# A change to a kernel

A Trainium2 kernel in raw Bass. Each change is traced through the code before it is run; then its result is given, and at the end why.

## The inputs

The reference program's inputs, by name, type and shape:

~~~text
L0_attn_a_hidden_states: float32 [2, 1024, 128]
L0_attn_a_norm_w: float32 [128]
L0_attn_a_W_in: float32 [128, 512]
L0_attn_a_conv_w: float32 [256, 1, 4]
L0_attn_a_W_x: float32 [256, 96]
L0_attn_a_W_dt: float32 [64, 256]
L0_attn_a_b_dt: float32 [256]
L0_attn_a_A_log: float32 [256, 16]
L0_attn_a_D_param: float32 [256]
L0_attn_a_W_out: float32 [256, 128]
L0_attn_b_W_query: float32 [128, 128]
L0_attn_b_W_key: float32 [128, 128]
L0_attn_b_W_value: float32 [128, 128]
L0_ffn_W1: float32 [128, 512]
L0_ffn_b1: float32 [512]
L0_ffn_quantum_phases: float32 [512]
L0_ffn_quantum_weights_real: float32 [512]
L0_ffn_quantum_weights_imag: float32 [512]
L0_ffn_W2: float32 [512, 128]
L0_ffn_b2: float32 [128]
~~~

## The kernel

This version passes the check below. Parts that the changes do not touch are left out, as marked.

~~~python
from contextlib import ExitStack
import numpy as np
import concourse.bass as bass
from concourse import mybir
ALU = mybir.AluOpType
ACT = mybir.ActivationFunctionType
AX_X = mybir.AxisListType.X
F32 = mybir.dt.float32
BF16 = mybir.dt.bfloat16
P = 128
BATCH, SEQ, D = 2, 1024, 128
TILES = SEQ // P
E, NST, RANK, KCONV = 256, 16, 64, 4
EH = E // P
F = 512
FC = F // P
CH = 512
NCH = SEQ // CH
TPC = CH // P
B_ROWS, C_ROWS, LOW_ROWS = (0, 64, 96), 32, 96
SLOTS = 4
STEPS = NST * EH
NPT = 4
# ... lines 24 to 41 left out
ALONE = (
    [("x_in", 0)] + convolved(0, 0) + [("taps", 0), ("x_out", 0, 1), ("x_out", 0, 0), ("softplus_tables", 0)]
    + [("norm_rest", 0), ("xdb", 0), ("xdb_out", 0), ("dt", 0, 0), ("dt", 0, 1), ("softplus", 0)]
    + [("b3_high", 0), ("b3_rest", 0), ("b3_mid", 0), ("b3_low", 0), ("du", 0)]
)
BESIDE = [
# ... lines 48 to 56 left out
    [("softplus", 1), ("norm", 1, 5), ("b3_rest", 1), ("turn", 3), ("x", 2, 0, 0)],
    [("du", 1), ("b3_mid", 1), ("turned", 3), ("x", 2, 0, 1)],
# ... lines 59 to 65 left out
    [("x_out", 3, 1), ("silu", 2), ("x1", 1)],
    [],
    [("xdb", 2)],
    [("xdb_out", 2), ("xdb", 3)],
    [("xdb_out", 3), ("b3_high", 2), ("dt", 2, 0), ("dt", 2, 1)],
    [("dt", 3, 0), ("b3_rest", 2)],
    [("softplus", 2), ("b3_mid", 2)],
    [("b3_low", 2)],
    [("z", 2, 0), ("z", 2, 1), ("b3_high", 3)],
    outs("z", 2) + [("z", 3, 0), ("du", 2)],
    [("z", 3, 1), ("half_turn", 0)],
    outs("z", 3) + [("half_turned", 0)],
    [],
    [],
]
HALVES = [("norm2", 0, 0), ("norm2", 0, 1), ("norm3", 0, 0), ("norm3", 0, 1), ("norm4", 0, 0), ("norm2", 1, 0),
          ("norm2", 1, 1), ("norm4", 0, 1), ("norm3", 1, 0), ("norm3", 1, 1), ("norm4", 1, 0), ("norm4", 1, 1)]
GROUPS = [h for h in HALVES if h[0] != "norm3"]
ROOTS_FIRST = 5
HT = TILES // 2
KEY = (4, 7, 10, 14, 17, 21, 24, 27)
PROJECT = 20
Y_OF_U = ((2, 3), (2, 3), (6, 9), (3, 7))
def key_tile_at(m, after):
    return KEY.index(m - after) if m - after in KEY else None
MIDWAY = {17: [("x", 3, 1, 1)], 24: [("dt", 3, 1)]}
NORM_PARTS = 3
for _p in range(NORM_PARTS):
    BESIDE[24].append(("half_norm", 0, _p))
def side_use(step):
    name, k = step[:2]
    if name == "half_turn":
        return [("half", k, 1)]
    if name in ("turn", "xdb"):
        return [(name, k, 1)]
    if name == "x_in":
        return [("x1", k, 1)]
    if name in ("z", "dt") or name == "x" and step[3] == 0:
        return [(f"{name}{step[2]}", k, 1)]
    return []
SIDE_USES = (
    sum((side_use(s) for s in TURN_FIRST + ALONE), [])
    + sum((side_use(s) for n in range(NST + 4) for s in MIDWAY.get(n, []) + BESIDE[n]), []) + [("out", 0, 1)]
    + sum((side_use(s) for n in range(NST + 4, 2 * NST) for s in MIDWAY.get(n, []) + BESIDE[n]), []) + [("out", 1, 1)]
    + [("half", 1, 1), ("half", 2, 1), ("qkv", (0, 0), 3), ("half", 3, 1), ("qkv", (0, 1), 3), ("out", 2, 1),
       ("half", 4, 1), ("half", 5, 1), ("out", 3, 1), ("half", 6, 1), ("half", 7, 1),
       ("half", 8, 1), ("qkv", (1, 0), 3), ("half", 9, 1), ("qkv", (1, 1), 3), ("half", 10, 1), ("half", 11, 1)]
# ... lines 113 to 118 stand in the diff
    for _i in range(_n):
        _bank = FIXED.get((_s, _b), SIDE + (BANK[-1] - SIDE + 1) % 3 if BANK else SIDE)
        BEFORE.append(len(BANK) - BANK[::-1].index(_bank) if _bank in BANK else 0)
        BANK.append(_bank)
    DONE[_s, _b] = len(BANK)
def build(nc, hidden, norm_w, w_in, conv_w, w_x, w_dt, b_dt, a_log, d_param, w_out,
          w_q, w_k, w_v, w1, b1, phases, q_real, q_imag, w2, b2, out):
    with ExitStack() as ctx:
        def sb(name, shape, dt=F32):
            return ctx.enter_context(nc.sbuf_tensor(name, shape, dt))
        def sem(name):
            return ctx.enter_context(nc.semaphore(name))
        x_tok = sb("x_tok", [P, BATCH * TILES, D])
# ... lines 132 to 138 stand in the diff
        w1_sb = sb("w1_sb", [P, F])
        w2_sb = sb("w2_sb", [P, FC, D])
# ... lines 141 to 157 stand in the diff
        trig = sb("trig", [P, 8, FC])
# ... lines 159 to 169 stand in the diff
        var_ln = sb("var_ln", [P, TILES])
        minus_half = sb("minus_half", [P, TILES])
        minus_one = sb("minus_one", [P, TILES])
        shift = sb("shift", [P, TILES])
        rstd = sb("rstd", [P, TILES])
        rstd2 = sb("rstd2", [P, TILES])
        one_rstd = sb("one_rstd", [P, TILES])
        minus_mean_rstd = sb("minus_mean_rstd", [P, TILES])
        u = sb("u", [P, BATCH, EH, SEQ])
        zs = sb("zs", [P, BATCH, EH, SEQ])
        delta = sb("delta", [P, BATCH, EH, SEQ])
        du = sb("du", [P, BATCH, EH, SEQ])
        xdb = sb("xdb", [P, SEQ])
        ebuf = sb("ebuf", [P, SEQ])
        sbuf_ = sb("sbuf_", [P, EH, SEQ])
        s2buf = sb("s2buf", [P, EH, SEQ])
# ... lines 186 to 192 stand in the diff
        rsum = sb("rsum", [P, 2])
        mx = sb("mx", [P, 2])
# ... lines 195 to 200 stand in the diff
        part = whole
        jbuf, sn, act_sb = as_slots(zs[:, 0, :, :]), as_slots(delta[:, 0, :, :]), as_slots(u[:, 0, :, :])
        pm = jbuf[:, :, :].rearrange("p (a s) t -> p a (s t)", a=2)
        pT = sn[:, :, :].rearrange("p (a s) (i d) -> p a (s i) d", a=2, d=P)
        vt = ebuf[:, :].rearrange("p (i d) -> p i d", d=D)
        def qT(b):
            return du[:, b, 0, :]
        def kT(b):
            return du[:, b, 1, :]
        bc_dram = nc.dram_tensor("bc_scratch", [BATCH, 2 * NST, SEQ], F32, kind="Internal").ap()
        ps = ctx.enter_context(nc.psum_tensor("ps", [P, 8, CH], F32))
        x_loaded = [sem(f"x_loaded{b}") for b in range(BATCH)]
        mamba_w_loaded = sem("mamba_w_loaded")
        x_rest_loaded = sem("x_rest_loaded")
        win_loaded = sem("win_loaded")
        wx_loaded = sem("wx_loaded")
        conv_w_loaded = sem("conv_w_loaded")
        taps_loaded = sem("taps_loaded")
        theta_loaded = sem("theta_loaded")
        sel_made = sem("sel_made")
        convolved_alone = sem("convolved_alone")
        small_w_loaded = sem("small_w_loaded")
        late_w_loaded = sem("late_w_loaded")
        consts_made = sem("consts_made")
        wproj_ready = sem("wproj_ready")
        wdt_cleared = sem("wdt_cleared")
        pool_chain = sem("pool_chain")
        act_chain = sem("act_chain")
        dve_chain = sem("dve_chain")
        win_scaled = sem("win_scaled")
        diag_ready = sem("diag_ready")
        trig_args = sem("trig_args")
        trig_done = sem("trig_done")
        a_exp = sem("a_exp")
        a_ready = sem("a_ready")
        side_filled = sem("side_filled")
        side_copied = sem("side_copied")
        xn_ready = sem("xn_ready")
        x1_ready = sem("x1_ready")
        x1_scales = sem("x1_scales")
        mamba_added = sem("mamba_added")
        var_ready = sem("var_ready")
        root_ready = sem("root_ready")
        wconv_ready = sem("wconv_ready")
        u_ready = sem("u_ready")
        z_ready = sem("z_ready")
        b3_high = sem("b3_high")
        b3_rest_ready = sem("b3_rest_ready")
        b3_mid_ready = sem("b3_mid_ready")
        b3_ready = sem("b3_ready")
        du_ready = sem("du_ready")
        c_stored = sem("c_stored")
        c_loaded = sem("c_loaded")
        dA_ready = sem("dA_ready")
# ... lines 255 to 260 stand in the diff
        y_added = sem("y_added")
        y2_ready = sem("y2_ready")
        hid_in_psum = sem("hid_in_psum")
        part_ready = sem("part_ready")
        turns_ready = sem("turns_ready")
        whole_ready = sem("whole_ready")
        sin_ready = sem("sin_ready")
        q_ready = sem("q_ready")
        act_ready = sem("act_ready")
        act_used = sem("act_used")
        out_read = sem("out_read")
        scores_ready = sem("scores_ready")
        mx_ready = sem("mx_ready")
        negm_ready = sem("negm_ready")
        probs_ready = sem("probs_ready")
        rinv_ready = sem("rinv_ready")
        pT_in_psum = sem("pT_in_psum")
        pT_low = sem("pT_low")
        pT_high = sem("pT_high")
        attn_out = sem("attn_out")
        attn_added = sem("attn_added")
        x_final = sem("x_final")
        stored = sem("stored")
        class Chain:
            def __init__(self, eng, s):
                self.eng, self.s, self.n = eng, s, 0
            def add(self, ins):
                ins.then_inc(self.s, 1)
                self.n += 1
            def wait(self):
                self.eng.wait_ge(self.s, self.n)
            def link(self, ins):
                self.add(ins)
                self.wait()
        def is0(v):
            return isinstance(v, int) and v == 0
        x_dram = hidden.rearrange("b (t p) d -> b p t d", p=P)
        out_dram = out.rearrange("b (t p) d -> b p t d", p=P)
        def x_of(b):
            return x_tok[:, b * TILES:(b + 1) * TILES, :]
        def half_of(b, h):
            return x_of(b)[:, h * HT:(h + 1) * HT, :]
        def flat(ap):
            return ap.rearrange("p a t -> p (a t)")
        def cols(k):
            return slice(k % NCH * CH, (k % NCH + 1) * CH)
        def b3_full(k):
            return xdb[:, cols(k)]
        def xT_of(b):
            return xnT[:, b, KCONV - 1:]
        def turned_out(i):
            last = max([-1] + [j for j in range(i) if HALVES[j][2] == HALVES[i][2]])
            return DONE["half", last] if last >= 0 else DONE["turn", NCH + HALVES[i][2]]
        win_v = win_sb[:, :].rearrange("k (s p c) -> k s c p", s=2, c=EH)
        wconv_v = wconv[:, :, :].rearrange("k j (p c) -> k j c p", c=EH)
        wdt_v = wdt_sb[:, :].rearrange("k (p c) -> k c p", c=EH)
        w1_v = w1_sb[:, :].rearrange("k (p c) -> k c p", c=FC)
        convw_v = convw_sb.rearrange("q (p c k) -> q k c p", c=EH, k=KCONV)
        N_WIN, N_SMALL, N_MAMBA, N_LATE = 2, 3, 1 + RANK // NST, 9
        block = ctx.enter_context(nc.Block())
        @block.sync
        def _(sp):
            sp.dma_start(half_of(0, 0), x_dram[0][:, 0:HT, :]).then_inc(x_loaded[0], 16)
            sp.dma_start(theta[:, :], phases.rearrange("(p c) -> p c", c=FC)).then_inc(theta_loaded, 16)
            sp.dma_start(normw_sb[:, :], norm_w.rearrange("(p o) -> p o", o=1)).then_inc(win_loaded, 16)
            sp.dma_start(win_sb[:, :], w_in).then_inc(win_loaded, 16)
            sp.dma_start(convw_sb, conv_w.rearrange("e o k -> (e o k)").partition_broadcast(P)).then_inc(conv_w_loaded, 16)
            sp.dma_start(wx_sb[:, :, :], w_x.rearrange("(p c) r -> p c r", c=EH)).then_inc(wx_loaded, 16)
            sp.dma_start(a_sb[:, :, :], a_log.rearrange("(p c) n -> p c n", c=EH)).then_inc(small_w_loaded, 16)
            sp.dma_start(bdt_sb[:, :], b_dt.rearrange("(p c) -> p c", c=EH)).then_inc(small_w_loaded, 16)
            sp.dma_start(dpar_sb[:, :], d_param.rearrange("(p c) -> p c", c=EH)).then_inc(small_w_loaded, 16)
            sp.dma_start(taps[:, :, :], conv_w.rearrange("(p c) o k -> p c (o k)", c=EH)).then_inc(taps_loaded, 16)
            sp.dma_start(half_of(0, 1), x_dram[0][:, HT:, :]).then_inc(x_rest_loaded, 16)
            sp.wait_ge(wdt_cleared, 1)
            for j in range(RANK // NST):
                sp.dma_start(wdt_sb[32 * j + NST:32 * (j + 1), :], w_dt[j * NST:(j + 1) * NST, :]).then_inc(mamba_w_loaded, 16)
            sp.dma_start(wout_sb[:, :, :], w_out.rearrange("(p c) d -> p c d", c=EH)).then_inc(mamba_w_loaded, 16)
            sp.dma_start(x_of(1), x_dram[1]).then_inc(x_loaded[1], 16)
            for dst, src in ((b1_sb, b1), (wr_sb, q_real), (wi_sb, q_imag)):
                sp.dma_start(dst[:, :], src.rearrange("(p c) -> p c", c=FC)).then_inc(late_w_loaded, 16)
            sp.dma_start(b2_sb[:, :], b2.partition_broadcast(P)).then_inc(late_w_loaded, 16)
            sp.dma_start(w1_sb[:, :], w1).then_inc(late_w_loaded, 16)
            sp.dma_start(w2_sb[:, :, :], w2.rearrange("(p c) d -> p c d", c=FC)).then_inc(late_w_loaded, 16)
            for dst, src in ((wq_sb, w_q), (wk_sb, w_k), (wv_sb, w_v)):
                sp.dma_start(dst[:, :], src).then_inc(late_w_loaded, 16)
            for q in range(BATCH * NCH):
                b, c = q // NCH, q % NCH
                sp.wait_ge(side_copied, DONE["xdb", q])
                sp.dma_start(bc_dram[b, NST:, c * CH:(c + 1) * CH], xdb[C_ROWS:C_ROWS + NST, cols(q)]).then_inc(c_stored, 16)
                sp.dma_start(bc_dram[b, 0:NST, c * CH:(c + 1) * CH], xdb[0:NST, cols(q)]).then_inc(c_stored, 16)
                sp.wait_ge(c_stored, 32 * (q + 1))
# ... lines 352 to 360 stand in the diff
                    sp.dma_start(c_all[:, 2 * g:2 * g + 2, :], src).then_inc(c_loaded, 16)
                    sp.wait_ge(c_loaded, 16 * (q * NST // 2 + g + 1))
            finals = [g for g in GROUPS if g[0] == "norm4"]
            for i, (_, b, h) in enumerate(finals):
                sp.wait_ge(x_final, i + 1)
                sp.dma_start(out_dram[b][:, h * HT:(h + 1) * HT, :], half_of(b, h)).then_inc(stored, 16)
            sp.wait_ge(stored, 16 * len(finals))
        @block.gpsimd
        def _(pool):
            chain = Chain(pool, pool_chain)
            g = nc.gpsimd
            g.memset(to_whole[:, :], ROUND).then_inc(pool_chain, 1)
            chain.n += 1
            chain.link(g.memset(ident[:, :], 0.0))
            g.affine_select(out=ident[:, :], in_=ident[:, :], compare_op=ALU.not_equal, fill=1.0, base=0,
                            pattern=[[-1, P]], channel_multiplier=1).then_inc(consts_made, 1)
            chain.link(g.memset(minus_half[:, :], -0.5))
            chain.link(g.memset(minus_one[:, :], -1.0))
            g.memset(wdt_sb[:, :], 0.0).then_inc(wdt_cleared, 1)
            def selected(row):
                return ident[:, row:row + NST]
            pool.wait_ge(consts_made, 1)
            g.tensor_tensor(sel[:, :], selected(B_ROWS[0]), selected(B_ROWS[1]), ALU.add).then_inc(sel_made, 1)
            pool.wait_ge(sel_made, 1)
            g.tensor_tensor(sel[:, :], sel[:, :], selected(B_ROWS[2]), ALU.add).then_inc(sel_made, 1)
            pool.wait_ge(sel_made, 2)
            g.tensor_copy(bsel[:, :, :], sel[:, :].unsqueeze(2).to_broadcast([P, NST, P])).then_inc(consts_made, 1)
            def root(n):
                if n < ROOTS_FIRST:
                    lo, hi = ((0, HT), (HT, TILES), (0, TILES), (0, TILES), (0, TILES))[n]
                    src, dst = (var_ln, rstd) if n in (2, 4) else (var_eps, rstd2)
                else:
                    h = HALVES[n - ROOTS_FIRST][2]
                    lo, hi, src, dst = h * HT, (h + 1) * HT, var_eps, rstd
                pool.wait_ge(var_ready, n + 1)
                g.tensor_tensor(dst[:, lo:hi], src[:, lo:hi], minus_half[:, lo:hi], ALU.pow).then_inc(root_ready, 1)
            def normalise(i):
                _, b, h = HALVES[i]
                lo, hi = h * HT, (h + 1) * HT
                root(ROOTS_FIRST + i)
                pool.wait_ge(root_ready, ROOTS_FIRST + i + 1)
                chain.link(g.tensor_tensor(shift[:, lo:hi], mv[:, lo:hi, 0], rstd[:, lo:hi], ALU.mult))
                chain.link(g.tensor_tensor(shift[:, lo:hi], shift[:, lo:hi], minus_one[:, lo:hi], ALU.mult))
                pool.wait_ge(side_filled, turned_out(i))
                for t in range(lo, hi):
                    ins = g.tensor_scalar(xn[:, t, :], x_of(b)[:, t, :], rstd[:, t:t + 1], shift[:, t:t + 1], ALU.mult, ALU.add)
                ins.then_inc(xn_ready, 1)
            root(0)
            pool.wait_ge(wx_loaded, 16)
            for row in B_ROWS:
                g.tensor_copy(wproj[:, :, row:row + NST], wx_sb[:, :, RANK:RANK + NST])
            g.tensor_copy(wproj[:, :, C_ROWS:C_ROWS + NST], wx_sb[:, :, RANK + NST:])
            for j in range(RANK // NST):
                ins = g.tensor_copy(wproj[:, :, 32 * j + NST:32 * (j + 1)], wx_sb[:, :, j * NST:(j + 1) * NST])
            ins.then_inc(wproj_ready, 1)
            root(1)
            root(2)
            def products(q, i, r):
                k = i * (2 * NPT) + (q * STEPS + 2 * r)
                c_row = flat(c_all[:, bass.ds(i * NPT + r, 1), :])
                for h in range(EH):
                    if h == 0 and r % 2 == 0:
                        pool.wait_ge(c_loaded, i * 32 + (16 * (q * NST // 2 + r // 2 + 1)))
                    pool.wait_ge(h_ready, k + (h + 1))
                    if not (q == 0 and is0(i) and r < 2):
                        pool.wait_ge(y_added, k + (h + 1 - SLOTS))
                    if not isinstance(i, int):
# ... lines 428 to 438 stand in the diff
                    root(k)
                elif name == "half_norm" and args[0] == NORM_PARTS - 1:
                    normalise(k)
                elif name == "du" and k >= NCH:
                    delta_u(k)
            def delta_u(k):
                b = k // NCH
                pool.wait_ge(side_copied, DONE["dt1", k])
                g.tensor_tensor(du[:, b, :, cols(k)], delta[:, b, :, cols(k)], u[:, b, :, cols(k)], ALU.mult).then_inc(du_ready, 1)
            def beside(n):
                for st in BESIDE[n]:
                    step(*st)
            for q in range(NCH):
                for n in range(NST):
                    products(q, n // NPT, n % NPT)
                    beside(NST * q + n)
            root(ROOTS_FIRST + 1)
            normalise(2)
            normalise(3)
            for m in range(2 * NST):
                products(NCH + m // NST, m % NST // NPT, m % NPT)
                if m == 5:
                    delta_u(NCH + 1)
                if m == 23:
                    normalise(4)
                elif m == 28:
                    normalise(5)
            root(ROOTS_FIRST + 6)
            normalise(7)
            root(ROOTS_FIRST + 8)
            root(ROOTS_FIRST + 9)
            normalise(10)
            root(ROOTS_FIRST + 11)
        @block.scalar
        def _(act):
            chain = Chain(act, act_chain)
            s = nc.scalar
            def exp_tables():
                s.preload_act_table_set("natural_log_exp_and_others")
            def softplus_tables():
                s.preload_act_table_set("softplus")
            def silu_sin_tables():
                s.preload_act_table_set("silu_and_others")
            def copy_out(use, dsts, bias=None, func=None, uses=1, first=0):
                for t, dst in enumerate(dsts):
                    w = FIRST[use] + first + t
                    act.wait_ge(side_filled, w + 1)
                    src = ps[:, BANK[w], :]
                    if func is not None and bias is None:
                        s.activation(dst, src, func).then_inc(side_copied, 1)
                    elif func is not None:
                        s.activation(dst, src, func, bias=bias).then_inc(side_copied, 1)
                    else:
                        s.copy(dst, src).then_inc(side_copied, uses)
            def halves(ap):
                return [ap[:, t * CH:(t + 1) * CH] for t in range(2)]
# ... lines 495 to 497 left out
            def step(name, k, *args):
# ... lines 499 to 503 left out
                elif name in ("x_out", "z_out"):
                    h = args[0]
                    if (name, k, h) == ("x_out", 0, 1):
                        act.wait_ge(convolved_alone, KCONV)
# ... lines 508 to 538 left out
                elif name == "b3_mid" and k:
                    act.wait_ge(b3_rest_ready, k + 1)
                    s.copy(b3[B_ROWS[1]:, b, cols(k)], b3_rest[B_ROWS[1]:, :]).then_inc(b3_mid_ready, 1)
# ... lines 542 to 553 left out
            def decays(q, i, r):
                b, c = q // NCH, q % NCH
                k = i * (2 * NPT) + (q * STEPS + 2 * r)
                for h in range(EH):
                    if not (q == 0 and is0(i) and r == 0):
                        act.wait_ge(h_ready, k + (h - 1))
                    s.activation(ps[:, DA + h, :], delta[:, b, h, c * CH:(c + 1) * CH], ACT.Exp,
                                 scale=a_sb[:, h, bass.ds(i * NPT + r, 1)]).then_inc(dA_ready, 1)
                    if c == 0 and not (is0(i) and r == 0):
                        sl = (2 * r + h - 2) % SLOTS
                        s.copy(state[:, bass.ds(i * (2 * NPT) + (2 * r + h - 2), 1)], hs[:, sl, CH - 1:CH])
            def last_states(q):
                for j in range(STEPS - 2, STEPS):
                    act.wait_ge(h_ready, q * STEPS + j + 1)
                    chain.add(s.copy(state[:, j:j + 1], hs[:, j % SLOTS, CH - 1:CH]))
            def mamba_out(q):
                copy_out(("out", q), [y2[:, 0, :]])
            def ffn(groups, aside):
                units = [FC * g_ + f for g_ in groups for f in range(FC)]
                late = {0: (1, 4), 2: (1,), 6: ()}[groups[0]]
                def turns(U):
                    act.wait_ge(hid_in_psum, U + 1)
                    s.activation(turn[:, U % SLOTS, :], ps[:, UP[(U - units[0]) % 3], :], ACT.Identity, bias=b1_turns[:, U % FC:U % FC + 1],
                                 scale=TENTH_TURN).then_inc(turns_ready, 1)
                def whole_turns(U):
                    act.wait_ge(turns_ready, U + 1)
                    s.activation(whole[:, U % SLOTS, :], turn[:, U % SLOTS, :], ACT.Identity, bias=to_whole[:, :]).then_inc(whole_ready, 1)
                def sine(U):
                    act.wait_ge(part_ready, U + 1)
                    s.activation(sn[:, U % SLOTS, :], part[:, U % SLOTS, :], ACT.Sin, scale=-2 * PI_LO).then_inc(sin_ready, 1)
# ... lines 584 to 627 left out
            for q in range(NCH):
                act.wait_ge(du_ready, q + 1)
                for n in range(NST):
                    decays(q, n // NPT, n % NPT)
# ... lines 632 to 645 left out
            act.wait_ge(q_ready, 2 * FC)
            for m in range(2 * NST):
# ... lines 648 to 650 left out
                decays(q, n // NPT, n % NPT)
# ... lines 652 to 711 left out
        def _(dve):
# ... lines 713 to 719 left out
            def twice_normed(lo, hi):
                chain.wait()
                v_.tensor_scalar(var_eps[:, lo:hi], mv[:, lo:hi, 1], 1.0 + RMS_EPS, RMS_EPS * LN_EPS, ALU.mult, ALU.add).then_inc(var_ready, 1)
# ... lines 723 to 739 left out
            def normalise(b, dst, scale, lo, hi, signal, every):
                for t in range(lo, hi):
                    ins = v_.tensor_scalar(dst[:, t, :], x_of(b)[:, t, :], mv[:, t, 0:1], scale[:, t:t + 1],
                                           ALU.subtract, ALU.mult)
# ... lines 744 to 753 left out
            def norm_step(b, p):
# ... lines 755 to 759 left out
                elif p == 5:
# ... lines 761 to 764 left out
                    v_.scalar_tensor_tensor(minus_mean_rstd[:, :], mv[:, :, 0], -1.0, rstd[:, :], ALU.mult, ALU.mult).then_inc(x1_scales, 1)
# ... lines 766 to 768 left out
            def step(name, k, *args):
                b = k // NCH
                if name == "norm":
                    norm_step(k, *args)
                elif name == "taps":
                    taps_alone()
                elif name == "norm_rest":
                    norm_rest()
                elif name == "coef":
                    coefficients()
                elif name == "half_norm":
                    half_norm(k, args)
                elif name == "x1" and k:
                    dve.wait_ge(x1_scales, k + 1)
                    for t in range(TILES):
                        ins = v_.tensor_scalar(x_of(k)[:, t, :], x_of(k)[:, t, :], one_rstd[:, t:t + 1], minus_mean_rstd[:, t:t + 1],
                                               ALU.mult, ALU.add)
                    ins.then_inc(x1_ready, 1)
                elif name == "b3_high" and k == 0:
                    dve.wait_ge(side_copied, DONE["xdb", k])
                    v_.tensor_copy(b3[:, b, cols(k)], b3_full(k)).then_inc(b3_high, 1)
                elif name == "b3_mid" and k == 0:
                    dve.wait_ge(b3_rest_ready, k + 1)
                    v_.tensor_copy(b3[B_ROWS[1]:, b, cols(k)], b3_rest[B_ROWS[1]:, :]).then_inc(b3_mid_ready, 1)
                elif name == "b3_rest":
                    dve.wait_ge(b3_high, k + 1)
                    if k:
                        dve.wait_ge(b3_ready, k)
                    low = slice(B_ROWS[1], P)
                    v_.tensor_tensor(b3_rest[low, :], b3_full(k)[low, :], b3[low, b, cols(k)], ALU.subtract).then_inc(b3_rest_ready, 1)
                elif name == "b3_low":
                    dve.wait_ge(b3_mid_ready, k + 1)
                    low = b3[LOW_ROWS:, b, cols(k)]
                    v_.tensor_tensor(low, b3_rest[LOW_ROWS:, :], low, ALU.subtract).then_inc(b3_ready, 1)
                elif name == "du" and k < NCH:
                    if k:
                        dve.wait_ge(side_copied, DONE["dt1", k])
                        v_.tensor_tensor(du[:, b, :, cols(k)], delta[:, b, :, cols(k)], u[:, b, :, cols(k)], ALU.mult).then_inc(du_ready, 1)
                        return
                    for h in range(EH):
                        dve.wait_ge(side_copied, DONE[f"dt{h}", k])
                        ins = v_.tensor_tensor(du[:, b, h, cols(k)], delta[:, b, h, cols(k)], u[:, b, h, cols(k)], ALU.mult)
                    ins.then_inc(du_ready, 1)
            def beside(n):
                for st in BESIDE[n]:
                    step(*st)
            def drive(q, i, r):
                b, c = q // NCH, q % NCH
                for h in range(EH):
                    if h == 0:
# ... lines 819 to 835 stand in the diff
                    if not (q == 0 and is0(i) and r < 2):
                        dve.wait_ge(prod_ready, k + (h + 1 - SLOTS))
                    initial = 0.0 if c == 0 else state[:, bass.ds(i * (2 * NPT) + (2 * r + h), 1)]
                    v_.tensor_tensor_scan(hs[:, sl, :], ps[:, DA + h, :], dbu[:, sl, :], initial, ALU.mult, ALU.add)\
                        .then_inc(h_ready, 1)
            def first_drive(q):
                dve.wait_ge(du_ready, q + 1)
                drive(q, 0, 0)
            def scan_state(q, i, r):
                first = (q, i, r) == (0, 0, 0)
                if first:
                    scan(q, i, r)
                if not (isinstance(i, int) and i * NPT + r == NST - 1):
                    drive(q, i + (r + 1) // NPT, (r + 1) % NPT)
                if q % NCH and i * NPT + r == 1:
                    gate(q - 1)
                if not first:
                    scan(q, i, r)
            def gate(q):
                b, c = q // NCH, q % NCH
                dve.wait_ge(y_added, STEPS * (q + 1))
                dve.wait_ge(z_ready, b + 1)
                for h in range(EH):
                    v_.tensor_tensor(y2[:, h, :], ps[:, YY + h, :], zs[:, b, h, c * CH:(c + 1) * CH], ALU.mult).then_inc(y2_ready, 1)
            def add_mamba(q):
                b, c = q // NCH, q % NCH
                dve.wait_ge(x1_ready, b + 1)
                xs = flat(x_of(b)[:, TPC * c:TPC * (c + 1), :])
                if q % NCH:
                    dve.wait_ge(side_filled, DONE["out", q])
                    src = ps[:, BANK[FIRST["out", q]], :]
                else:
                    dve.wait_ge(side_copied, DONE["out", q])
                    src = y2[:, 0, :]
                v_.tensor_tensor(xs, src, xs, ALU.add).then_inc(mamba_added, 1)
                dve.wait_ge(mamba_added, q + 1)
            def half_normalise(i):
                _, b, h = HALVES[i]
                root_known(ROOTS_FIRST + i)
                dve.wait_ge(xn_ready, 2 * BATCH + i)
                dve.wait_ge(side_filled, turned_out(i))
                normalise(b, xn, rstd, h * HT, (h + 1) * HT, xn_ready, HT)
            def ffn(groups, aside):
                units = [FC * g_ + f for g_ in groups for f in range(FC)]
                def minus_part(U):
                    sl = U % SLOTS
                    dve.wait_ge(whole_ready, U + 1)
                    v_.scalar_tensor_tensor(part[:, sl, :], whole[:, sl, :], ROUND, turn[:, sl, :], ALU.subtract, ALU.subtract)\
                        .then_inc(part_ready, 1)
                def quantum(U):
                    sl, f = U % SLOTS, U % FC
                    dve.wait_ge(sin_ready, U + 1)
                    if U >= SLOTS:
                        dve.wait_ge(act_used, U - SLOTS + 1)
                    v_.scalar_tensor_tensor(act_sb[:, sl, :], sn[:, sl, :], coef[:, f:f + 1], ps[:, UP[(U - units[0]) % 3], :], ALU.mult, ALU.add)\
                        .then_inc(q_ready, 1)
                def relu(U):
                    sl, f = U % SLOTS, U % FC
                    dve.wait_ge(q_ready, U + 1)
                    v_.tensor_scalar(act_sb[:, sl, :], act_sb[:, sl, :], b1_sb[:, f:f + 1], 0.0, ALU.add, ALU.max).then_inc(act_ready, 1)
                def add_out(g_):
                    norm, b, h = GROUPS[g_]
                    dve.wait_ge(act_used, FC * (g_ + 1))
# ... lines 899 to 906 left out
                for n in range(n_units + lag):
# ... lines 908 to 919 left out
                    if n >= lag and units[n - lag] % FC == FC - 1:
                        add_out(units[n - lag] // FC)
            def row_max(J, par, bank):
# ... lines 923 to 925 left out
                v_.tensor_scalar(negm[:, par:par + 1], mx[:, par:par + 1], -QK, None, ALU.mult).then_inc(negm_ready, 1)
# ... lines 927 to 931 left out
            def add_attention(J, par, bank):
# ... lines 933 to 935 left out
                v_.scalar_tensor_tensor(xs, ps[:, bank, 0:D], rinv[:, par:par + 1], xs, ALU.mult, ALU.add).then_inc(attn_added, 1)
            v_.memset(xnT[:, :, 0:KCONV - 1], 0.0)
# ... lines 938 to 942 left out
            chain.link(v_.tensor_scalar(kk, theta[:, :], INV_2PI, ROUND, ALU.mult, ALU.add))
            chain.link(v_.tensor_scalar(kk, kk, ROUND, None, ALU.subtract))
            chain.link(v_.scalar_tensor_tensor(r, kk, -C1, theta[:, :], ALU.mult, ALU.add))
            chain.link(v_.scalar_tensor_tensor(r, kk, -C2, r, ALU.mult, ALU.add))
            chain.link(v_.scalar_tensor_tensor(rho[:, :], kk, -C3, r, ALU.mult, ALU.add))
# ... lines 948 to 950 left out
            v_.tensor_scalar(win_sb[:, :], win_sb[:, :], normw_sb[:, :], None, ALU.mult).then_inc(win_scaled, 1)
            dve.wait_ge(conv_w_loaded, 16)
            dve.wait_ge(win_scaled, 1)
            def scaled_taps(h):
                for tap in range(KCONV):
                    v_.tensor_tensor(wconv_v[:, tap, h, :], win_v[:, 0, h, :], convw_v[:, tap, h, :], ALU.mult).then_inc(wconv_ready, 1)
            scaled_taps(0)
            chain.link(v_.tensor_scalar(kk, rho[:, :], np.pi / 2, None, ALU.add))
            chain.link(v_.tensor_scalar(r, kk, np.pi, -TWO_PI, ALU.is_gt, ALU.mult))
            chain.link(v_.tensor_tensor(kk, kk, r, ALU.add))
            chain.add(v_.tensor_scalar(rho_turns[:, :], rho[:, :], INV_2PI, None, ALU.mult))
            chain.add(v_.tensor_scalar(trig[:, 0, :], rho[:, :], PI_LO, -PI_LO, ALU.min, ALU.max))
            v_.tensor_scalar(trig[:, 1, :], kk, PI_LO, -PI_LO, ALU.min, ALU.max).then_inc(trig_args, 1)
            dve.wait_ge(a_exp, 1)
            v_.tensor_scalar(a_sb[:, :, :], a_sb[:, :, :], -1.0, None, ALU.mult).then_inc(a_ready, 1)
            def taps_alone():
                dve.wait_ge(taps_loaded, 16)
                dve.wait_ge(side_filled, DONE["x1", 0])
                src, dst = ps[:, BANK[FIRST["x1", 0]], :], u[:, 0, 1, 0:CH]
                v_.tensor_scalar(dst, src, taps[:, 1, KCONV - 1:KCONV], None, ALU.mult).then_inc(convolved_alone, 1)
                for d in range(1, KCONV):
                    dve.wait_ge(convolved_alone, d)
                    v_.scalar_tensor_tensor(dst[:, d:], src[:, :CH - d], taps[:, 1, KCONV - 1 - d:KCONV - d], dst[:, d:],
                                            ALU.mult, ALU.add).then_inc(convolved_alone, 1)
            def norm_rest():
# ... lines 976 to 985 left out
                for h in range(EH):
                    v_.tensor_scalar(diag_d[:, h, :], ident[:, :], dpar_sb[:, h:h + 1], None, ALU.mult).then_inc(diag_ready, 1)
            def coefficients():
                dve.wait_ge(late_w_loaded, 16 * N_LATE)
                dve.wait_ge(trig_done, 1)
                chain.link(v_.tensor_tensor(trig[:, 6, :], trig[:, 5, :], wr_sb[:, :], ALU.mult))
                chain.link(v_.tensor_tensor(trig[:, 7, :], trig[:, 4, :], wi_sb[:, :], ALU.mult))
                chain.link(v_.tensor_tensor(trig[:, 6, :], trig[:, 6, :], trig[:, 7, :], ALU.add))
                chain.link(v_.tensor_tensor(trig[:, 6, :], trig[:, 6, :], wi_sb[:, :], ALU.mult))
                chain.link(v_.tensor_scalar(coef[:, :], trig[:, 6, :], 0.1, None, ALU.mult))
                chain.link(v_.scalar_tensor_tensor(b1_turns[:, :], b1_sb[:, :], TENTH_TURN, rho_turns[:, :], ALU.mult, ALU.add))
# ... lines 997 to 999 left out
            for q in range(NCH):
                for n in range(NST):
                    scan_state(q, n // NPT, n % NPT)
# ... lines 1003 to 1007 left out
            def aside(n, j):
                if (n, j) == (4, 1):
                    step("b3_rest", 2 * NCH - 1)
# ... lines 1011 to 1024 left out
            for m in range(2 * NST):
                q, n = NCH + m // NST, m % NST
                scan_state(q, n // NPT, n % NPT)
# ... lines 1028 to 1098 left out
        def _(pe):
# ... lines 1100 to 1112 left out
            def step(name, k, *args):
# ... lines 1114 to 1126 left out
                elif name == "x":
                    h, part = args
                    use = (f"x{h}", k)
                    if (k, h, part) == (1, 1, 0):
                        pe.wait_ge(wconv_ready, EH * KCONV)
# ... lines 1132 to 1134 left out
                    for tap in (2 * part, 2 * part + 1):
                        if k == 0 and h == 0:
                            pe.wait_ge(wconv_ready, tap + 1)
                        ins = mm(ps[:, bank, :], wconv_v[:, tap, h, :], xnT[:, b, tap + c * CH:tap + (c + 1) * CH],
                                 start=(tap == 0), stop=(tap == KCONV - 1))
# ... lines 1140 to 1167 left out
            def b_row(q, i, r):
                b, c = q // NCH, q % NCH
                if not (q == 0 and is0(i) and r == 0):
                    pe.wait_ge(dbu_ready, i * (2 * NPT) + (q * STEPS + 2 * r))
                mm(ps[:, BB, :], flat(bsel[:, bass.ds(i * NPT + r, 1), :]), b3[:, b, c * CH:(c + 1) * CH],
                   start=True, stop=True).then_inc(B_ready, 1)
            def y_sum(q, i, r):
                for h in range(EH):
                    pe.wait_ge(prod_ready, i * (2 * NPT) + (q * STEPS + 2 * r + h + 1))
                    mm(ps[:, YY + h, :], ident[:, :], prod[:, (2 * r + h) % SLOTS, :], start=is0(i) and r == 0, stop=True,
                       skip_group_check=True).then_inc(y_added, 1)
            def y_of_u(q, h):
                b, c = q // NCH, q % NCH
                mm(ps[:, YY + h, :], diag_d[:, h, :], u[:, b, h, c * CH:(c + 1) * CH], start=False, stop=True, skip_group_check=True)
            def scan_state(q, i, r):
                state_n = i * NPT + r if isinstance(i, int) else None
# ... lines 1184 to 1190 left out
                if state_n != NST - 2 and state_n != NST - 1:
                    b_row(q, i + (r + 2) // NPT, (r + 2) % NPT)
# ... lines 1193 to 1200 left out
                if state_n in Y_OF_U[q]:
                    y_of_u(q, Y_OF_U[q].index(state_n))
                if state_n != 0:
                    y_sum(q, i - (1 if r == 0 else 0), (r - 1) % NPT)
                elif q % NCH:
                    y_sum(q - 1, NST // NPT - 1, NPT - 1)
            def project_y(q):
                pe.wait_ge(y2_ready, EH * (q + 1))
                if q >= NCH:
                    pe.wait_ge(attn_added, (q - NCH + 1) * NPT)
                bank = side_bank(("out", q), 0)
                for i in range(TPC):
                    for h in range(EH):
                        ins = mm(ps[:, bank, i * D:(i + 1) * D], y2[:, h, i * P:(i + 1) * P], wout_sb[:, h, :],
                                 start=(h == 0), stop=(h == EH - 1), skip_group_check=True)
                ins.then_inc(side_filled, 1)
            def up(U, first):
                _, b, h = GROUPS[U // FC]
                if U >= 3:
                    pe.wait_ge(q_ready, U - 2)
                if U % FC == 0:
                    pe.wait_ge(side_copied, DONE["half", HALVES.index(GROUPS[U // FC])])
                mm(ps[:, UP[(U - first) % 3], :], w1_v[:, U % FC, :], xT_of(b)[:, cols(h)], start=True, stop=True).then_inc(hid_in_psum, 1)
            def ffn(groups, aside, gated=0, split=()):
                units = [FC * g_ + f for g_ in groups for f in range(FC)]
                def down(U):
                    g_, f = U // FC, U % FC
# ... lines 1228 to 1235 left out
                    for i in range(TPC):
                        ins = mm(ps[:, SUM[g_ % 2], i * D:(i + 1) * D], act_sb[:, U % SLOTS, i * P:(i + 1) * P], w2_sb[:, f, :],
                                 start=False, stop=(f == FC - 1), skip_group_check=True)
# ... lines 1239 to 1249 left out
            def qkv(b, h, q=True, k=True, v=True):
                pe.wait_ge(side_copied, DONE["half", HALVES.index(("norm3", b, h))])
# ... lines 1252 to 1262 left out
            def scores(kt, b, bank, halves=(0, 1)):
                for t in halves:
                    ins = mm(ps[:, bank + t, :], kt, qT(b)[:, t * CH:(t + 1) * CH], start=True, stop=True)
# ... lines 1266 to 1289 left out
            for q in range(NCH):
                for n in range(NST):
                    if q and n == NST - 1:
                        pe.wait_ge(late_w_loaded, 16 * N_LATE)
                        pe.wait_ge(dbu_ready, STEPS * NCH)
                        up(0, 0)
                    scan_state(q, n // NPT, n % NPT)
# ... lines 1297 to 1300 left out
            def aside(n, j):
                if (n, j) == (0, 0):
                    y_sum(NCH - 1, NST // NPT - 1, NPT - 1)
# ... lines 1304 to 1309 left out
                elif (n, j) == (8, 0):
                    pe.wait_ge(q_ready, 2 * FC - 1)
# ... lines 1312 to 1315 left out
            for m in range(2 * NST):
                q, n = NCH + m // NST, m % NST
                if m == 2 * NST - 1:
                    pe.wait_ge(dbu_ready, STEPS * NCH * BATCH)
                    up(2 * FC, 2 * FC)
# ... lines 1321 to 1324 left out
                scan_state(q, n // NPT, n % NPT)
# ... lines 1326 to 1353 left out
            def aside(n, j):
                if (n, j) == (0, 0):
                    y_sum(2 * NCH - 1, NST // NPT - 1, NPT - 1)
# ... lines 1357 to 1377 left out
            pe.wait_ge(q_ready, 6 * FC)
# ... lines 1379 to 1388 left out
            for j in range(TILES):
# ... lines 1390 to 1396 left out
                else:
                    up(6 * FC, 6 * FC)
# ... lines 1399 to 1408 left out
def kernel(**inputs):
# ... lines 1410 to 1421 left out
    return tuple(r.results[0][f"out_{i}_dram"] for i in range(len(_OUTS)))[0]
~~~

## The check

Each version is built for the chip and then run in the instruction-level simulator with its race detector on. The run must end, and the outputs must be finite and agree with the reference within bounds. A version can fail by a data race, a semaphore race, a deadlock, NaN or inf, wrong values, a read of memory that it has not written, or a refusal by the build. The simulator fills memory that was never written with NaN and refuses most reads of bytes that still belong to an earlier tile.

## Change 1, to the kernel above

~~~diff
--- before.py
+++ after.py
@@ -113,6 +113,8 @@
 )
 FIRST, DONE = {}, {}
 FIXED = {("out", 2): SIDE + 2, ("half", 4): SIDE + 2, ("half", 10): DA}
+POOL_STATES = tuple(range(NPT - 1, NST, 2))
+B_FIRST = 2
 BANK, BEFORE = [], []
 for _s, _b, _n in SIDE_USES:
     FIRST[_s, _b] = len(BANK)
@@ -132,7 +134,6 @@
         xn = sb("xn", [P, TILES, D])
         xnT = sb("xnT", [P, BATCH, KCONV - 1 + SEQ])
         win_sb = sb("win_sb", [P, 2 * E])
-        wx_sb = sb("wx_sb", [P, EH, RANK + 2 * NST])
         wproj = sb("wproj", [P, EH, P])
         wdt_sb = sb("wdt_sb", [P, E])
         wout_sb = sb("wout_sb", [P, EH, D])
@@ -141,17 +142,14 @@
         wq_sb = sb("wq_sb", [P, D])
         wk_sb = sb("wk_sb", [P, D])
         wv_sb = sb("wv_sb", [P, D])
-        normw_sb = sb("normw_sb", [P, 1])
         wconv = sb("wconv", [P, KCONV, E])
         bdt_sb = sb("bdt_sb", [P, EH])
         dpar_sb = sb("dpar_sb", [P, EH])
         a_sb = sb("a_sb", [P, EH, NST])
         b1_sb = sb("b1_sb", [P, FC])
-        theta = sb("theta", [P, FC])
         wr_sb = sb("wr_sb", [P, FC])
         wi_sb = sb("wi_sb", [P, FC])
         b2_sb = sb("b2_sb", [P, D])
-        rho = sb("rho", [P, FC])
         rho_turns = sb("rho_turns", [P, FC])
         b1_turns = sb("b1_turns", [P, FC])
         to_whole = sb("to_whole", [P, 1])
@@ -159,11 +157,8 @@
         coef = sb("coef", [P, FC])
         ident = sb("ident", [P, P])
         diag_d = sb("diag_d", [P, EH, P])
-        sel = sb("sel", [P, NST])
         bsel = sb("bsel", [P, NST, P], BF16)
         b3 = sb("b3", [P, BATCH, SEQ], BF16)
-        b3_rest = sb("b3_rest", [P, CH])
-        taps = sb("taps", [P, EH, KCONV])
         stats = sb("stats", [P, TILES, 6])
         mv = sb("mv", [P, TILES, 2])
         var_eps = sb("var_eps", [P, TILES])
@@ -186,7 +181,7 @@
         c_all = sb("c_all", [P, NST, CH])
         dbu = sb("dbu", [P, SLOTS, CH])
         hs = sb("hs", [P, SLOTS, CH])
-        b_rows = sb("b_rows", [P, NST // NPT, CH])
+        b_rows = sb("b_rows", [P, len(POOL_STATES), CH])
         prod = sb("prod", [P, SLOTS, CH])
         state = sb("state", [P, STEPS])
         y2 = sb("y2", [P, EH, CH])
@@ -195,6 +190,11 @@
         negm = sb("negm", [P, 2])
         rinv = sb("rinv", [P, 2])
         convw_sb = hs[:, 0:E * KCONV // CH, :].rearrange("p s t -> p (s t)")
+        b3_rest = y2[:, EH - 1, :]
+        wx_sb = c_all[:, NST - 1, 0:EH * (RANK + 2 * NST)].rearrange("p (c r) -> p c r", c=EH)
+        taps = c_all[:, NST - 2, 0:EH * KCONV].rearrange("p (c k) -> p c k", c=EH)
+        sel = c_all[:, NST - 3, 0:NST]
+        theta, rho, normw_sb = c_all[:, NST - 4, 0:FC], c_all[:, NST - 4, FC:2 * FC], c_all[:, NST - 4, 2 * FC:2 * FC + 1]
         def as_slots(t):
             return t.rearrange("p h (s t) -> p (h s) t", t=CH)
         turn, whole = as_slots(sbuf_[:, :, :]), as_slots(s2buf[:, :, :])
@@ -255,6 +255,7 @@
         B_ready = sem("B_ready")
         dbu_ready = sem("dbu_ready")
         b_loaded = sem("b_loaded")
+        b_rest_loaded = sem("b_rest_loaded")
         pool_dbu_ready = sem("pool_dbu_ready")
         h_ready = sem("h_ready")
         prod_ready = sem("prod_ready")
@@ -352,9 +353,12 @@
                 for g in range(NST // 2):
                     if g == (NST // 2 - 1 if q else 1):
                         if q:
-                            sp.wait_ge(pool_dbu_ready, NST // NPT * q)
-                        src = bc_dram[b, NPT - 1:NST:NPT, c * CH:(c + 1) * CH].partition_broadcast(P)
-                        sp.dma_start(b_rows[:, :, :], src).then_inc(b_loaded, 16)
+                            sp.wait_ge(pool_dbu_ready, len(POOL_STATES) * q)
+                        src = bc_dram[b, NPT - 1:NPT + 2 * B_FIRST - 2:2, c * CH:(c + 1) * CH].partition_broadcast(P)
+                        sp.dma_start(b_rows[:, 0:B_FIRST, :], src).then_inc(b_loaded, 16)
+                    if g == (NST // 2 - 1 if q else 2):
+                        src = bc_dram[b, NPT - 1 + 2 * B_FIRST:NST:2, c * CH:(c + 1) * CH].partition_broadcast(P)
+                        sp.dma_start(b_rows[:, B_FIRST:, :], src).then_inc(b_rest_loaded, 16)
                     if q:
                         sp.wait_ge(prod_ready, STEPS * (q - 1) + 4 * (g + 1))
                     src = bc_dram[b, NST + 2 * g:NST + 2 * g + 2, c * CH:(c + 1) * CH].partition_broadcast(P)
@@ -428,11 +432,12 @@
                         pool.nop(nofuse=True)
                     sl = (2 * r + h) % SLOTS
                     g.tensor_tensor(prod[:, sl, :], hs[:, sl, :], c_row, ALU.mult).then_inc(prod_ready, 1)
-                if r == 1:
+                if i * NPT + r + 2 in POOL_STATES:
                     b, c = q // NCH, q % NCH
-                    pool.wait_ge(b_loaded, 16 * (q + 1))
+                    row = POOL_STATES.index(i * NPT + r + 2)
+                    pool.wait_ge(b_loaded if row < B_FIRST else b_rest_loaded, 16 * (q + 1))
                     pool.wait_ge(du_ready, q + 1)
-                    g.tensor_tensor(dbu[:, SLOTS - 1, :], b_rows[:, i, :], du[:, b, 1, c * CH:(c + 1) * CH], ALU.mult)\
+                    g.tensor_tensor(dbu[:, SLOTS - 1, :], b_rows[:, row, :], du[:, b, 1, c * CH:(c + 1) * CH], ALU.mult)\
                         .then_inc(pool_dbu_ready, 1)
             def step(name, k, *args):
                 if name == "root":
@@ -819,17 +824,17 @@
                         dve.wait_ge(B_ready, i * NPT + (q * NST + r + 1))
                     if not (q == 0 and is0(i) and r < 2):
                         dve.wait_ge(h_ready, i * (2 * NPT) + (q * STEPS + 2 * r + h + 1 - SLOTS))
-                    if (r, h) == (NPT - 1, 1):
+                    if i * NPT + r in POOL_STATES and h == 1:
                         continue
                     v_.tensor_tensor(dbu[:, (2 * r + h) % SLOTS, :], ps[:, BB, :], du[:, b, h, c * CH:(c + 1) * CH], ALU.mult)\
-                        .then_inc(dbu_ready, EH if r == NPT - 1 else 1)
+                        .then_inc(dbu_ready, EH if i * NPT + r in POOL_STATES else 1)
             def scan(q, i, r):
                 c = q % NCH
                 k = i * (2 * NPT) + (q * STEPS + 2 * r)
                 for h in range(EH):
                     sl = (2 * r + h) % SLOTS
-                    if (r, h) == (NPT - 1, 1):
-                        dve.wait_ge(pool_dbu_ready, NST // NPT * q + i + 1)
+                    if i * NPT + r in POOL_STATES and h == 1:
+                        dve.wait_ge(pool_dbu_ready, len(POOL_STATES) * q + POOL_STATES.index(i * NPT + r) + 1)
                     else:
                         dve.wait_ge(dbu_ready, k + (h + 1))
                     dve.wait_ge(dA_ready, k + (h + 1))
~~~

### Trace

1. Diff, hunk by hunk.
- Constants: `POOL_STATES` = 3,5,7,9,11,13,15 (7 states), `B_FIRST` = 2.
- Allocations: `wx_sb`, `normw_sb`, `theta`, `rho`, `sel`, `b3_rest`, `taps` lose their own space; `b_rows` grows from 4 to 7 rows.
- Views: `b3_rest` becomes `y2[:, 1, :]`; `wx_sb`, `taps` and `sel` take `c_all` rows 15, 14 and 13; `theta`, `rho`, `normw_sb` share row 12.
- One more semaphore, `b_rest_loaded`.
- SP: the `b_rows` load splits in two, and the wait becomes `len(POOL_STATES) * q`.
- Pool: `dbu` slot 3 is made for every state n+2 in `POOL_STATES`.
- DVE `drive` and `scan`: the condition `r == NPT - 1` becomes membership of `POOL_STATES`.

2. Space, in bytes per partition.
- `x_tok` 8192, `xn` 4096, `xnT` 8216, `win_sb` 2048, `wproj`/`wdt_sb`/`wout_sb` 3072, `w1_sb`+`w2_sb` 4096, wq/wk/wv 1536, `wconv` 4096: 35352.
- Small weights, `trig`, `coef`: 884, giving 36236.
- `ident` 512, `diag_d` 1024, `bsel` 4096, `b3` 4096, stats/mv/var_eps 288, eight 32-byte columns 256: 46508.
- `u`, `zs`, `delta`, `du` 65536; `xdb`, `ebuf` 8192; `sbuf_`, `s2buf` 16384: 136620.
- `c_all` 32768, `dbu` 8192, `hs` 8192, `b_rows` 14336, `prod` 8192, `state` 128, `y2` 4096, four pairs 32: 212556.

The Trainium skill's SBUF page gives about 208 KiB usable after the descriptor scratch. That leaves a few hundred bytes, or fewer if every tensor is padded to 32 bytes (276 of padding). It fits narrowly; small builder constants are not visible.

3. Row indices. `bc_dram[b, NPT - 1:NPT + 2 * B_FIRST - 2:2]` is 3:6:2, rows 3 and 5, into `b_rows[:, 0:2]`. The rest is 7:16:2, rows 7,9,11,13,15, five rows into `b_rows[:, 2:]`. `POOL_STATES.index` gives 3→0, 5→1, 7→2, 15→6. Shapes and contents agree.

4. Does Pool overwrite `dbu` slot 3 before its reader finishes? Odd states have r = 1 or 3, so (2r+1)%4 = 3 always. After `products` of state n, Pool has passed `pool.wait_ge(h_ready, k + (h + 1))` with h=1, which is the scan of state n that read slot 3. First trip n=1: h_ready ≥ 2+2 = 4, then state 3 is written. Middle trip n=7 writes state 9. Last trip n=13 writes state 15. At n=15, 17 is not a member and nothing is written. State 1 of the next chunk is written by DVE, behind `h_ready` ≥ 32q+2+1+1-4 = 32q, the previous chunk's state 15. Slot 3 alternates cleanly.

5. Counts. In a Pool state the h=0 multiply adds `EH` = 2 to `dbu_ready`, so after state n the count is 32q+2(n+1). `scan` waits k+1 for h=0, and k+2 only in non-Pool states. PE's `b_row` waits 2 per earlier state: the sole reader of `BB` in a Pool state is that h=0 multiply, so its completion covers the bank. `pool_dbu_ready` rises by 7 per chunk: state 3 of chunk q waits 7q+1, state 15 waits 7q+7. Consistent.

6. Can the two load semaphores mix chunks? At q≥1 both loads are issued at g=7, after `pool_dbu_ready` ≥ 7q. Each Pool multiply of chunk q-1 had first waited 16q on its own load semaphore: rows 0–1 on `b_loaded`, rows 2–6 on `b_rest_loaded`. So both loads had landed and been consumed. One DMA per semaphore is in flight. At q=0 the loads stand at g=1 and g=2 with no wait on products.

7. Is there a new cycle between Pool and DVE? Suppose Pool stalls in `beside(n)`. DVE can scan n+2 at most anyway, because scan n+3 waits `prod_ready` of state n+1. If n is odd, the multiply for n+2 was issued inside `products(n)`; if n is even, n+2 is not a Pool state and n+1 was served after `products(n-1)`. The added wait therefore blocks nothing earlier than before. On SP, the wait for 7q sits ahead of the g=7 wait for all 32 products of chunk q-1, and the multiply for state 15 precedes the products of states 14 and 15. SP at g≤6 needs only chunk q-1 products. No cycle.

8. `c_all` rows 12–15 as early storage: what precedes the q=0 loads at g=6 and g=7? SP first passes `side_copied` ≥ `DONE["xdb", 0]`.
- `taps`: ACT waits `convolved_alone` ≥ `KCONV` before `x_out` (0,1), ahead of `xdb_out` (0) in its own stream; the fourth increment is the last `taps` reader.
- `theta`, `rho`, `normw_sb`: all printed readers stand earlier in DVE's stream than `taps_alone`. `coefficients` reads `rho_turns`, not `rho`. The skill's tensor-engine page calls the DVE queue strict FIFO, so the `convolved_alone` signal comes after them.
- `wx_sb`, `sel`: Pool reads `sel` for `bsel`, then copies `wx_sb`, and the last copy raises `wproj_ready`. Each core takes its share in order, and completion needs all eight cores. PE's wait before the xdb matmul is among the left-out lines, but `wproj` has no other producer signal.

The early DMAs into these rows are each awaited by their readers, so no late landing can overwrite C rows. `products` reads a row only behind `c_loaded`.

9. `b3_rest` in `y2[64:, 1]`.
- k=0 and k=1: chunk 1's B rows must be finished before chunk 1 is driven, while `gate(0)` runs at chunk 1, state 1. `b3_low` waits `b3_mid_ready`, so ACT's read is over too.
- k=2: could DVE write while PE still reads `y2` in `project_y(0)`? `("out", 0, 1)` sits after the uses of `BESIDE[0..19]`. The list occupies at most 33 lines for 32 entries, which puts `("xdb", 3)` at entry 20 or 21, after out 0. ACT's line `[("xdb_out", 3), ("b3_high", 2), ...]` waits for xdb 3's fill, hence out 0's, before raising `b3_high`; DVE's `b3_rest` waits that. The projection has finished reading.
- `gate(1)` needs the final `y_sum` of chunk 1, issued in PE's aside (0,0), after DVE's `b3_low` (2).
- k=3: DVE writes in aside (4,1). Its own waits do not name `project_y(1)`. `add_mamba(1)` does, through `dve.wait_ge(side_filled, DONE["out", 1])`, and half 1 needs its result before unit 4's `up`. Its call is in left-out lines; nothing printed puts it after the aside.
- `gate(2)` at m=17 follows `b3_low` (3), which chunk 3's B row needs.

`mamba_out` writes only `y2[:, 0, :]`.

10. Legality. The views start at partition 0, element aligned. `normw_sb` stays [P, 1]. The two subtractions on `b3_rest` keep partitions 64 and 96 on both SBUF inputs, as `b3_full(k)[low]` and `b3[low]` start there too. Pool touches only SBUF. One more semaphore stays within the 256 on the core, of which some are reserved.

11. Weighing. No fault was found. The riskiest new access is the k=3 write of `b3_rest` over `y2` while PE may project chunk 1; the line that closes it is the `side_filled` wait in `add_mamba`, whose call site is unprinted. Next is the SBUF margin of a few hundred bytes. The forecast is that the build fits and the run agrees with the reference.

Verdict before the run: it passes the check (chance of passing: 83 in 100).

### Result

The version passed the check. It also gave the right result on a Trainium2 chip.

## Why change 1 passed

A near version failed with a semaphore race:

~~~text
SemaphoreRace: Pool (I-376) waits for semaphore $146 b_loaded >= 48, which can be met by SP (I-127) (incremented it to 48) and also by SP (I-128) (incremented it to 64): on hardware the wait may pass after either.
~~~

From that version to this one:

~~~diff
--- before.py
+++ after.py
@@ -256,4 +256,5 @@
         dbu_ready = sem("dbu_ready")
         b_loaded = sem("b_loaded")
+        b_rest_loaded = sem("b_rest_loaded")
         pool_dbu_ready = sem("pool_dbu_ready")
         h_ready = sem("h_ready")
@@ -358,5 +359,5 @@
                     if g == (NST // 2 - 1 if q else 2):
                         src = bc_dram[b, NPT - 1 + 2 * B_FIRST:NST:2, c * CH:(c + 1) * CH].partition_broadcast(P)
-                        sp.dma_start(b_rows[:, B_FIRST:, :], src).then_inc(b_loaded, 16)
+                        sp.dma_start(b_rows[:, B_FIRST:, :], src).then_inc(b_rest_loaded, 16)
                     if q:
                         sp.wait_ge(prod_ready, STEPS * (q - 1) + 4 * (g + 1))
@@ -435,5 +436,5 @@
                     b, c = q // NCH, q % NCH
                     row = POOL_STATES.index(i * NPT + r + 2)
-                    pool.wait_ge(b_loaded, 16 * (2 * q + (1 if row < B_FIRST else 2)))
+                    pool.wait_ge(b_loaded if row < B_FIRST else b_rest_loaded, 16 * (q + 1))
                     pool.wait_ge(du_ready, q + 1)
                     g.tensor_tensor(dbu[:, SLOTS - 1, :], b_rows[:, row, :], du[:, b, 1, c * CH:(c + 1) * CH], ALU.mult)\
~~~

The near version broke at the split `b_rows` load. For q ≥ 1 SP issues both halves back to back at `g == NST // 2 - 1`, with `sp.wait_ge(pool_dbu_ready, len(POOL_STATES) * q)` ahead of both and no wait between them.

In the near version both halves raised `b_loaded`. At q = 1 a row below `B_FIRST` waited for 16 * (2 * 1 + 1) = 48, while the two transfers took the count from 32 to 48 to 64. The message gives exactly this: `b_loaded >= 48` can be met by SP I-127 or by I-128. The skill's DMA page supplies the rule. A DMA's 16 increments come from up to 16 independent engines, completion is not FIFO per issuing engine, and two DMAs in flight on one semaphore let the second fill the first one's count. Pool could then have read rows 0 and 1 before they landed.

Here `.then_inc(b_rest_loaded, 16)` and `pool.wait_ge(b_loaded if row < B_FIRST else b_rest_loaded, 16 * (q + 1))` give each half its own count. The next pair is issued only after all seven Pool multiplies of the chunk before, each of which waited on its own half. So each semaphore has one transfer in flight, and 16 * (q + 1) has one source.

The trace in hindsight. The forecast was right. Step 6 decided it: "One DMA per semaphore is in flight", with 7q multiplies and a wait of 16q behind each reissue.

Step 2's total, 212556 bytes against about 208 KiB, recounts correctly; the build accepting the kernel settles that margin. Step 8 left PE's wait on `wproj` to unprinted lines. Step 9 left the call of `add_mamba(1)` to them, and its ACT `b3_high` branch for k = 2 is unprinted too. The checker's pass reports no race on those reused bytes, though it does not show which unprinted lines order them. Step 11 ranked the `y2` overlap first, while the near version broke at the load semaphores, which step 6 had already closed.

To carry over. When one load is split into two DMAs issued without a wait between them, check that no consumer's count can be filled by a transfer that it does not count: give each transfer in flight its own semaphore, or let the consumer wait for the full count of both, and order the reissue behind the readers.
